# A change to a kernel

A Trainium2 kernel in Tile for eight cores. Each change is traced through the code before it is run; then its result is given, and at the end why.

## The inputs

From the reference program:

~~~python
kernel_name = 'mk_cond_resid_d2_seqx_r2_a6448d'
_drawn_inputs = setup_float32
def setup_float32(seed: int=0):
    np.random.seed(seed)
    _w = jnp.asarray
    def _rec_inputs():
        import jax
        import jax.numpy as jnp
        _rk = jax.random.key(0)
        x = -0.000125 + 0.9999 * jax.random.normal(jax.random.fold_in(_rk, 1), (64, 128, 512), jnp.float32)
        _lenS = 128 - jax.random.randint(jax.random.fold_in(_rk, 7), (64,), 0, max(1, 128 // 4) + 1, jnp.int32)
        _lenS2 = 128 - jax.random.randint(jax.random.fold_in(_rk, 8), (64,), 0, max(1, 128 // 4) + 1, jnp.int32)
        cond_1024 = -0.00493535 + 1.00056 * jax.random.normal(jax.random.fold_in(_rk, 11), (64, 512), jnp.float32)
        return (x, cond_1024)
    x, cond_1024 = _rec_inputs()
    def _L0_cond_setup():
        import jax, jax.numpy as jnp
        import numpy as np
        import math
        D = 512
        H = 512
        key = jax.random.key(0)
        k1, k2, k3, k4 = jax.random.split(key, 4)
        x = jax.random.normal(k1, (64, 256, D), dtype=jnp.float32)
        h0 = jax.random.normal(k2, (64, H), dtype=jnp.float32)
        Wx = jax.random.normal(k3, (D, 4 * H), dtype=jnp.float32) / math.sqrt(D)
        Wh = jax.random.normal(k4, (H, 4 * H), dtype=jnp.float32) / math.sqrt(H)
        b = jnp.zeros((4 * H,), dtype=jnp.float32)
        return {'x': x, 'h0': h0, 'Wx': Wx, 'Wh': Wh, 'b': b}
    _L0_cond_all = _L0_cond_setup()
    _L0_cond_in = {k: v for k, v in _L0_cond_all.items() if k in ('Wx', 'Wh', 'b')}
    del _L0_cond_all
    def _L1_cond_setup():
        import jax, jax.numpy as jnp
        import numpy as np
        import math
        N, T, D, H = (128, 256, 512, 512)
        key = jax.random.key(0)
        k1, k2, k3, k4 = jax.random.split(key, 4)
        x = jax.random.normal(k1, (N, T, D), dtype=jnp.float32)
        h0 = jax.random.normal(k2, (N, H), dtype=jnp.float32)
        Wx = jax.random.normal(k3, (D, H), dtype=jnp.float32) / math.sqrt(D)
        Wh = jax.random.normal(k4, (H, H), dtype=jnp.float32) / math.sqrt(H)
        b = jnp.zeros((H,), dtype=jnp.float32)
        return {'x': x, 'h0': h0, 'Wx': Wx, 'Wh': Wh, 'b': b}
    _L1_cond_all = _L1_cond_setup()
    _L1_cond_in = {k: v for k, v in _L1_cond_all.items() if k in ('Wx', 'Wh', 'b')}
    del _L1_cond_all
    return {'x': x, 'cond_1024': cond_1024, 'L0_cond_Wx': _L0_cond_in['Wx'], 'L0_cond_Wh': _L0_cond_in['Wh'], 'L0_cond_b': _L0_cond_in['b'], 'L1_cond_Wx': _L1_cond_in['Wx'], 'L1_cond_Wh': _L1_cond_in['Wh'], 'L1_cond_b': _L1_cond_in['b']}
def setup_float32(seed=0):
    import zlib
    import numpy as np
    out = dict(_drawn_inputs(seed))
    spreads = {'L0_cond_b': (0.0, 0.1), 'L1_cond_b': (0.0, 0.1)}
    factors = {}
    for name, (base, spread) in spreads.items():
        noise = np.random.default_rng([zlib.crc32(name.encode()), seed]).standard_normal(out[name].shape)
        drawn = base * np.exp(spread * noise) if base else spread * noise
        out[name] = jnp.asarray(drawn.astype(out[name].dtype))
    for name, factor in factors.items():
        out[name] = (out[name] * factor).astype(out[name].dtype)
    return out
def setup_inputs():
    return {k: jnp.asarray(v).astype(jnp.bfloat16) for k, v in setup_float32(0).items()}
~~~

## The kernel

This version passes the check below.

~~~python
import concourse.bass as bass
import concourse.tile as tile
from concourse import mybir
from concourse.libnrt import ArmIdentity
from concourse.masks import make_identity
from concourse.replica_groups import get_dma_mask_from_physical
BF = mybir.dt.bfloat16
F32 = mybir.dt.float32
ACT = mybir.ActivationFunctionType
ALU = mybir.AluOpType
ENG = mybir.EngineType
T = 128
D = 512
KT = D // 128
NS = 7
SR = 9
NB = 10
BT = 64
TC = 8
SEND = [16, 16, 16, 15, 15, 8, 8, 7, 6, 5, 4, 3, 2, 2, 1, 1, 1, 1, 1]
NQ = 8
I_, F_, O_, G_ = 0, 512, 1024, 1536
HW = 30
COLS = {"fA": F_, "iA": I_, "gA": G_, "oA": O_, "fB": F_ + 256, "iB": I_ + 256, "gB": G_ + 256, "oB": O_ + 256}
GROUPS = [("iA", "oB"), ("fA", "gB"), ("gA",), ("iB",), ("oA",), ("fB",)]
CAP = [12, 12, 24, 24, 24, 24]
COVER = [3, 8, 5, 10, 11, 16]
PW = 480
def make_plan():
    seq = [(0, 3), (2, 2), (1, 3), (3, 2), (4, 1), (2, 2), (0, 2), (5, 1), (1, 3), (3, 2), (4, 2)]
    singles = [2, 5, 3, 4]
    n = 0
    t = sum(w for _, w in seq)
    while t < T:
        for g, w in ((0, 3), (None, 2), (1, 3), (None, 2), (None, 2)):
            if g is None:
                g = singles[n % 4]
                n += 1
            seq.append((g, w))
            t += w
    ends, t = [], 0
    for g, w in seq:
        ends.append((g, t, t + w))
        t += w
    plan = []
    for x, (g, t0, e) in enumerate(ends):
        if e >= T:
            continue
        later = [e2 for g2, _, e2 in ends[x + 1:] if g2 == g]
        n = min(later + [T]) - e
        assert n <= CAP[g]
        plan.append((g, t0, e, n))
    for g in range(len(GROUPS)):
        assert COVER[g] == min(e for g2, _, e, _ in plan if g2 == g)
    return plan
def input_shard_spec():
    return {}
def load_w(eng, w, d, g):
    eng.dma_start(out=w[:, :, g:g + D], in_=d[:, g:g + D].rearrange("(k p) n -> p k n", p=128))
def starts_of(sizes):
    out, t = [], 0
    for n in sizes:
        out.append(t)
        t += n
    assert t == T
    return out
def rnn_body(tc, ins, outs, recv, rsem, psum, sb, ident):
    nc = tc.nc
    out = outs[0]
    cond = ins["cond_1024"]
    x_w, h_w, b_w = ins["L1_cond_Wx"], ins["L1_cond_Wh"], ins["L1_cond_b"]
    wx = sb.tile([128, KT, D], BF, name="r_wx")
    wh = sb.tile([128, KT, D], BF, name="r_wh")
    brow = sb.tile([128, 128], BF, name="r_brow")
    cnd = sb.tile([BT, D], BF, name="r_cnd")
    nc.vector.memset(brow[:], 0.0)
    nc.sync.dma_start(out=cnd[:], in_=cond[:, :])
    nc.sync.dma_start(out=brow[0:KT, :], in_=b_w[:].rearrange("(m p) -> m p", p=128))
    nc.sync.dma_start(out=wx[:], in_=x_w[:, :].rearrange("(k p) n -> p k n", p=128))
    nc.scalar.dma_start(out=wh[:], in_=h_w[:, :].rearrange("(k p) n -> p k n", p=128))
    NC = NS * NB
    cps = psum.tile([128, KT, 128], BF, name="cps", tag="tp", bufs=2)
    for k in range(KT):
        nc.tensor.transpose(cps[:, k, 0:BT], cnd[:, k * 128:(k + 1) * 128], ident[0:BT, 0:BT])
    h = sb.tile([128, KT, NC], BF, name="r_h0")
    cc = cps[:]
    for k in range(KT):
        nc.vector.tensor_copy(out=h[:, k, :].rearrange("p (s b) -> p s b", s=NS),
                              in_=bass.AP(cc.tensor, cc.offset + k * 128, [list(cc.ap[0]), [SR, NS], [1, NB]]))
    chunk_of = {}
    for c, (s, n) in enumerate(zip(starts_of(SEND), SEND)):
        for j in range(n):
            chunk_of[s + j] = (c, j)
    with tc.sbuf_pool(name="r_rot", bufs=4) as rot, tc.manual_schedule(
        engines={ENG.PE, ENG.Activation, ENG.DVE, ENG.Pool}
    ):
        zs = {}
        def proj(t):
            c, j = chunk_of[t]
            if j == 0:
                with tc.tile_critical(done={(rsem[c], NS * NQ): [recv[c][:]]}):
                    nc.tensor.wait_ge(rsem[c], NS * NQ, synchronizes=[nc.tensor.lower_ap(recv[c][:])])
            z = psum.tile([128, KT, NC], F32, name="r_z", tag="z", bufs=4)
            nc.tensor.matmul(z[:].rearrange("p m n -> p (m n)"), lhsT=brow[:],
                             rhs=ident[:, 0:KT].unsqueeze(2).to_broadcast([128, KT, NC]),
                             start=True, stop=False, skip_group_check=True)
            for m in range(KT):
                for k in range(KT):
                    nc.tensor.matmul(z[:, m, :].rearrange("p (s b) -> p s b", s=NS),
                                     lhsT=wx[:, k, m * 128:(m + 1) * 128], rhs=recv[c][:, :, k, j, :],
                                     start=False, stop=False, skip_group_check=True)
            zs[t] = z
        groups = []
        for s, n in zip(starts_of(SEND), SEND):
            t = s
            while t < s + n:
                w = 2 if t + 1 < s + n else 1
                groups.append((t, w, t + w == s + n))
                t += w
        group_of = {t + i: (gi, i) for gi, (t, w, _) in enumerate(groups) for i in range(w)}
        oT, osb = {}, {}
        def finish(gi):
            t, w, last = groups[gi]
            c = chunk_of[t][0]
            s, n = starts_of(SEND)[c], SEND[c]
            o = oT.pop(gi)
            tp = psum.tile([128, KT, 128], BF, name="tp", tag="tp", bufs=2)
            for k in range(KT):
                nc.tensor.transpose(tp[0:w * BT, k, :], o[:, k, 0:w, :].rearrange("p i b -> p (i b)"), ident[:])
            if c not in osb:
                osb[c] = rot.tile([128, (n + 1) // 2, D], BF, name="o_sb", tag="o_sb", bufs=3)
            q = (t - s) // 2
            nc.vector.tensor_copy(out=osb[c][0:w * BT, q, :], in_=tp[0:w * BT, :, :].rearrange("p k d -> p (k d)"))
            if last:
                for i in range(2):
                    m = (n + 1 - i) // 2
                    if m:
                        nc.sync.dma_start(
                            out=out[:, s + i:s + i + 2 * m - 1:2, :],
                            in_=osb[c][i * BT:(i + 1) * BT, 0:m, :])
        proj(0)
        done = 0
        for t in range(T):
            z = zs.pop(t)
            for m in range(KT):
                for k in range(KT):
                    nc.tensor.matmul(z[:, m, :], lhsT=wh[:, k, m * 128:(m + 1) * 128], rhs=h[:, k, :],
                                     start=False, stop=(k == KT - 1), skip_group_check=True)
            h = rot.tile([128, KT, NC], BF, name="r_h", tag="r_h")
            nc.scalar.activation(h[:], z[:], ACT.Tanh)
            gi, i = group_of[t]
            if gi not in oT:
                oT[gi] = rot.tile([128, KT, 2, BT], BF, name="oT", tag="oT")
            c, j = chunk_of[t]
            nc.vector.tensor_tensor(out=oT[gi][:, :, i, 0:NS * SR].rearrange("p k (s b) -> p k s b", s=NS),
                                    in0=h[:].rearrange("p k (s b) -> p k s b", s=NS)[:, :, :, 0:SR],
                                    in1=recv[c][:, :, :, j, 0:SR].rearrange("p s k b -> p k s b"), op=ALU.add)
            nc.gpsimd.tensor_tensor(out=oT[gi][:, :, i, NS * SR], in0=h[:, :, NC - 1],
                                    in1=recv[c][:, NS - 1, :, j, SR], op=ALU.add)
            if done < gi:
                finish(done)
                done += 1
            if t + 1 < T:
                proj(t + 1)
        while done < len(groups):
            finish(done)
            done += 1
def lstm_body(tc, ins, recv, rsem, psum, sb, ident, pid, wx, wh, brow):
    nc = tc.nc
    x, cond = ins["x"], ins["cond_1024"]
    pid = nc.s_assert_within(pid, 1, NS, skip_runtime_bounds_check_because="this arm runs on cores 1 to 7 only")
    row = (pid - 1) * SR
    nch = T // TC
    T0 = 2 * TC
    x0 = sb.tile([NB * TC, T0 // TC, D], BF, name="x0")
    cnd = sb.tile([NB, D], BF, name="cnd")
    for c in range(T0 // TC):
        nc.sync.dma_start(out=x0[:, c, :], in_=x[bass.ds(row, NB), c * TC:(c + 1) * TC, :])
    nc.gpsimd.dma_start(out=cnd[:], in_=cond[bass.ds(row, NB), :])
    load_w(nc.scalar, wx, ins["L0_cond_Wx"], O_)
    load_w(nc.scalar, wh, ins["L0_cond_Wh"], I_)
    load_w(nc.sync, wh, ins["L0_cond_Wh"], G_)
    load_w(nc.sync, wh, ins["L0_cond_Wh"], O_)
    load_w(nc.sync, wx, ins["L0_cond_Wx"], F_)
    load_w(nc.sync, wh, ins["L0_cond_Wh"], F_)
    xr = sb.tile([128, KT, NB, T], BF, name="xr")
    for b in range(NB):
        nc.sync.dma_start_transpose(out=xr[:, :, b, :],
                                    in_=x[bass.ds(row + b, 1), :, :].rearrange("o t d -> (o t) d"))
    FG = [sb.tile([128, KT, NB], F32, name=f"FG{i}") for i in range(2)]
    IG = [sb.tile([128, KT, NB, 2], F32, name=f"IG{i}") for i in range(2)]
    GV = [sb.tile([128, KT, NB, 2], F32, name=f"GV{i}") for i in range(2)]
    for tl in IG + GV[0:1]:
        nc.vector.memset(tl[:], 0.0)
    hz = sb.tile([128, T + 1, KT, HW], BF, name="hz")
    nc.vector.memset(hz[:, 0:4].rearrange("p t k w -> p (t k w)").bitcast(F32), 0.0)
    sstart = starts_of(SEND)
    send_of = {}
    for c, (s, n) in enumerate(zip(sstart, SEND)):
        for j in range(n):
            send_of[s + j] = (c, j)
    def send(c, xs):
        for arm in tc.SwitchCoreId([ENG.Pool], n=128):
            rank = arm.logical % 8
            if rank == 0:
                continue
            dst = PA[arm.logical - rank]
            mask = get_dma_mask_from_physical(arm.pa.phys, dst.phys)
            bits = [i for i in range(16) if mask >> i & 1][:NQ]
            nc.gpsimd.remote_dma(recv[c][:, rank - 1].rearrange("p k t b -> p (k t b)"),
                                 xs[:].rearrange("p k t b -> p (k t b)"),
                                 remote_sem=rsem[c], local_sem=None, pid=dst.pnc, routing_id=dst.rid,
                                 dma_engine_mask=sum(1 << i for i in bits))
    with tc.sbuf_pool(name="rot", bufs=3) as rot, tc.manual_schedule(
        engines={ENG.PE, ENG.Activation, ENG.DVE, ENG.Pool}
    ):
        xT = sb.tile([128, KT, T, NB], BF, name="xT")
        cbank = psum.tile([128, 512], F32, name="cbank", tag="kc")
        CC = [cbank[:, i * KT * NB * 2:(i + 1) * KT * NB * 2].rearrange("p (k b i) -> p k b i", k=KT, b=NB)
              for i in range(2)]
        nc.vector.memset(cbank[:, 0:2 * KT * NB * 2], 0.0)
        def transpose_x(c, extra):
            xps = psum.tile([128, KT + 1, 128], BF, name="xps", tag="k6")
            for k in range(KT):
                nc.tensor.transpose(xps[:, k, 0:NB * TC], x0[:, c, k * 128:(k + 1) * 128], ident[0:NB * TC, 0:NB * TC])
            extra(xps[:, KT, :])
            nc.vector.tensor_copy(out=xT[:, :, c * TC:(c + 1) * TC, :].rearrange("p k t b -> p k b t"),
                                  in_=xps[:, 0:KT, 0:NB * TC].rearrange("p k (b t) -> p k b t", b=NB))
            return xps[:, KT, :]
        bias = sb.tile([128, 16], F32, name="bias")
        bps = transpose_x(0, lambda p: nc.tensor.transpose(p[:, 0:16], brow[0:16, :], ident[0:16, 0:16]))
        nc.vector.tensor_copy(out=bias[:], in_=bps[:, 0:16])
        def load_xt(c):
            nc.gpsimd.tensor_copy(out=xT[:, :, c * TC:(c + 1) * TC, :],
                                  in_=xr[:, :, :, c * TC:(c + 1) * TC].rearrange("p k b t -> p k t b"))
        def open_bank(n):
            return psum.tile([128, 512], F32, name=f"z{n}", tag=f"k{n}")
        where = {}
        def first_bias(gr, z):
            idn = ident[:]
            r = [COLS[name] // 128 for name in GROUPS[gr]]
            nc.tensor.matmul(z[:, 0:PW], lhsT=brow[:],
                             rhs=bass.AP(idn.tensor, idn.offset + r[0],
                                         [list(idn.ap[0]), [r[-1] - r[0], len(r)], [1, 2], [0, CAP[gr] * NB]]),
                             start=True, stop=False, skip_group_check=True)
        def put_bias(gr, z, half, n):
            bt = bias[:]
            ms = CAP[gr] * NB
            if len(GROUPS[gr]) == 2:
                r, q, w = COLS[GROUPS[gr][half]] // 128, 2 * half, 2
            else:
                r, q, w = COLS[GROUPS[gr][0]] // 128 + half, half, 1
            nc.vector.tensor_copy(
                out=bass.AP(z.tensor, z.offset + q * ms, [list(z.ap[0]), [ms, w], [1, n * NB]]),
                in_=bass.AP(bt.tensor, bt.offset + r, [list(bt.ap[0]), [1, w], [0, n * NB]]))
        def proj_ops(gr, z, b, n, parts=(0, 1)):
            ops = []
            for p, name in enumerate(GROUPS[gr]):
                if p not in parts:
                    continue
                for m in range(2):
                    for k in range(KT):
                        def mm(cl=COLS[name] + m * 128, q=(2 * p + m) * CAP[gr] * NB, k=k):
                            nc.tensor.matmul(z[:, q:q + n * NB], lhsT=wx[:, k, cl:cl + 128],
                                             rhs=xT[:, k, b:b + n, :].rearrange("p t b -> p (t b)"),
                                             start=False, stop=False, skip_group_check=True)
                        ops.append(mm)
            return ops
        def run(ops):
            for op in ops:
                op()
        def move(gr, z, b):
            for p, name in enumerate(GROUPS[gr]):
                where[name] = (z, 2 * p * CAP[gr] * NB, CAP[gr] * NB, b)
        banks = [open_bank(n)[:] for n in range(len(GROUPS))]
        for gr in range(len(GROUPS)):
            first_bias(gr, banks[gr])
            move(gr, banks[gr], 0)
        run(proj_ops(2, banks[2], 0, COVER[2]))
        run(proj_ops(1, banks[1], 0, COVER[1], (1,)))
        def h0(p):
            for k in range(KT):
                nc.tensor.transpose(p[:, k * 16:k * 16 + NB], cnd[:, k * 128:(k + 1) * 128], ident[0:NB, 0:NB])
        cps = transpose_x(1, h0)
        nc.vector.tensor_copy(out=hz[:, 0, :, 0:NB],
                              in_=cps[:, 0:KT * 16].rearrange("p (k b) -> p k b", k=KT)[:, :, 0:NB])
        for gr in (0, 4, 3):
            run(proj_ops(gr, banks[gr], 0, COVER[gr]))
        spare = open_bank(6)[:]
        first_bias(0, spare)
        plan = make_plan()
        loads = {3: 2, 6: 3, 9: 4}
        for c in range(5, nch):
            loads[TC * c - 24] = c
        loaded = T0
        nxt, total = [], 0
        for t in range(T):
            c, j = divmod(t, TC)
            if plan and plan[0][2] == t:
                gr = plan.pop(0)[0]
                assert not nxt
                move(gr, spare, t)
                spare, banks[gr] = banks[gr], spare
            if plan and plan[0][1] == t:
                gr, _, b, n = plan[0]
                assert b + n <= loaded
                nxt = proj_ops(gr, spare, b, n)
                total = len(nxt)
            def rec(name, ks, ms=(0, 1)):
                if name[0] == "f" and t == 0:
                    return
                z, q, w, b = where[name]
                for m in ms:
                    cl = COLS[name] + m * 128
                    o = bass.AP(z.tensor, z.offset + q + m * w + (t - b) * NB, [list(z.ap[0]), [1, HW]])
                    for k in ks:
                        nc.tensor.matmul(o, lhsT=wh[:, k, cl:cl + 128], rhs=hz[:, t, k, :],
                                         start=False, stop=(k == KT - 1), skip_group_check=True)
            f, i, g = FG[t % 2], IG[t % 2], GV[t % 2]
            cn, cp = CC[t % 2], CC[(t + 1) % 2]
            so = rot.tile([128, KT, NB], F32, name="so", tag="so")
            th = rot.tile([128, KT, NB], F32, name="th", tag="th")
            S = {"A": slice(0, 2), "B": slice(2, 4)}
            def zv(name):
                z, q, w, b = where[name]
                return bass.AP(z.tensor, z.offset + q + (t - b) * NB, [list(z.ap[0]), [w, 2], [1, NB]])
            gates = {}
            def fgate(q):
                if t == 0:
                    return
                s = S[q]
                nc.scalar.activation(f[:, s], zv("f" + q), ACT.Sigmoid)
                nc.vector.tensor_tensor(out=g[:, s, :, 1], in0=f[:, s], in1=cp[:, s, :, 1], op=ALU.mult)
            def igate(q):
                nc.scalar.activation(i[:, S[q], :, 1], zv("i" + q), ACT.Sigmoid)
            def ggate(q):
                last = nc.scalar.activation(g[:, S[q], :, 0], zv("g" + q), ACT.Tanh)
                gates[q] = last.ins.name
            def scan(q):
                s = S[q]
                wait = nc.vector.engine_nop()
                tc.add_manual_dep(wait.ins, gates[q],
                                  mybir.DependencyInfo(mybir.DependencyClass.Sync, mybir.DependencyReason.DATA),
                                  reason="gates")
                nc.vector.tensor_tensor_scan(
                    cn[:, s].rearrange("p m b i -> p (m b i)"), i[:, s].rearrange("p m b i -> p (m b i)"),
                    g[:, s].rearrange("p m b i -> p (m b i)"), 0.0, ALU.mult, ALU.add)
            def ogate(q):
                nc.scalar.activation(so[:, S[q]], zv("o" + q), ACT.Sigmoid)
            def thc(q):
                nc.scalar.activation(th[:, S[q]], cn[:, S[q], :, 1], ACT.Tanh)
            def hout(q):
                nc.vector.tensor_tensor(out=hz[:, t + 1, S[q], 0:NB], in0=so[:, S[q]], in1=th[:, S[q]], op=ALU.mult)
            lo, hi = (0, 1), (2, 3)
            for name in ("fA", "iA", "gA", "fB", "iB"):
                rec(name, lo)
            rec("gB", lo, (0,))
            rec("fA", hi)
            fgate("A")
            rec("iA", hi)
            igate("A")
            rec("gA", hi)
            ggate("A")
            scan("A")
            rec("fB", hi)
            fgate("B")
            rec("iB", hi)
            igate("B")
            rec("oA", lo + hi)
            ogate("A")
            thc("A")
            hout("A")
            rec("gB", hi, (0,))
            rec("gB", lo + hi, (1,))
            ggate("B")
            scan("B")
            if t in loads:
                load_xt(loads[t])
                loaded = TC * (loads[t] + 1)
            rec("oB", lo + hi)
            ogate("B")
            if t == 0:
                run(proj_ops(1, banks[1], 0, COVER[1], (0,)))
                run(proj_ops(5, banks[5], 0, COVER[5]))
            if nxt:
                _, w0, w1, _ = plan[0]
                keep = total - total * (t + 1 - w0) // (w1 - w0)
                while len(nxt) > keep:
                    nxt.pop(0)()
            thc("B")
            hout("B")
            for x, (gr, w0, w1, n) in enumerate(plan[:2]):
                if t + 1 == w0:
                    z = banks[plan[0][0]]
                    put_bias(gr, z, 0, n)
                    if w1 == w0 + 1:
                        put_bias(gr, z, 1, n)
                elif t == w0 and t > 0 and w1 > w0 + 1:
                    put_bias(gr, spare, 1, n)
            if t + 4 <= T:
                nc.vector.memset(hz[:, t + 4].rearrange("p k w -> p (k w)").bitcast(F32), 0.0)
            sc, sj = send_of[t]
            if sj == 0:
                xs = rot.tile([128, KT, SEND[sc], NB], BF, name="xs", tag="xs")
            for s in S.values():
                nc.gpsimd.tensor_tensor(out=xs[:, s, sj, :], in0=hz[:, t + 1, s, 0:NB], in1=xT[:, s, t, :],
                                        op=ALU.add)
            if sj == SEND[sc] - 1:
                send(sc, xs)
PA = {}
for _k in range(128):
    _a = ArmIdentity(_k, n=128)
    PA[_a.logical] = _a.pa
def kernel(tc, ins, outs):
    nc = tc.nc
    pid = nc.partition_id()
    rsem = [tc.alloc_semaphore(f"rsem{c}") for c in range(len(SEND))]
    with tc.sbuf_pool(name="sb", bufs=1) as sb:
        recv = [sb.tile([128, NS, KT, n, NB], BF, name=f"recv{c}") for c, n in enumerate(SEND)]
        wx = sb.tile([128, KT, 4 * D], BF, name="wx")
        wh = sb.tile([128, KT, 4 * D], BF, name="wh")
        brow = sb.tile([128, 128], BF, name="brow")
        nc.vector.memset(brow[:], 0.0)
        load_w(nc.sync, wx, ins["L0_cond_Wx"], I_)
        nc.gpsimd.dma_start(out=brow[0:16, :], in_=ins["L0_cond_b"][:].rearrange("(m p) -> m p", p=128))
        load_w(nc.scalar, wx, ins["L0_cond_Wx"], G_)
        ident = sb.tile([128, 128], BF, name="ident")
        make_identity(nc, ident[:])
        with tc.If(pid == 0) as cmp:
            with tc.psum_pool(name="psr", bufs=1) as psum, tc.sbuf_pool(name="sbr", bufs=1) as sbr:
                rnn_body(tc, ins, outs, recv, rsem, psum, sbr, ident)
        with cmp.Else():
            with tc.psum_pool(name="psl", bufs=1) as psum, tc.sbuf_pool(name="sbl", bufs=1) as sbl:
                lstm_body(tc, ins, recv, rsem, psum, sbl, ident, pid, wx, wh, brow)
~~~

## The check

Each version is built for the chip and then run in the instruction-level simulator with its race detector on. The run must end, and the outputs must be finite and agree with the reference within bounds. A version can fail by a data race, a semaphore race, a deadlock, NaN or inf, wrong values, a read of memory that it has not written, or a refusal by the build. The simulator fills memory that was never written with NaN and refuses most reads of bytes that still belong to an earlier tile. Tile gives a tile its slot at its first write; tiles of one tag take their slots in the order in which the code first writes them, while other ready work may be reordered; a deadlock over slots is found when the kernel is built.

## Change 1, to the kernel above

~~~diff
--- before.py
+++ after.py
@@ -22,22 +22,16 @@
 I_, F_, O_, G_ = 0, 512, 1024, 1536
 HW = 30
 COLS = {"fA": F_, "iA": I_, "gA": G_, "oA": O_, "fB": F_ + 256, "iB": I_ + 256, "gB": G_ + 256, "oB": O_ + 256}
-GROUPS = [("iA", "oB"), ("fA", "gB"), ("gA",), ("iB",), ("oA",), ("fB",)]
-CAP = [12, 12, 24, 24, 24, 24]
-COVER = [3, 8, 5, 10, 11, 16]
+GROUPS = [("iB", "oB"), ("iA", "gB"), ("fA", "oA"), ("gA",), ("fB",)]
+CAP = [12, 12, 12, 24, 24]
+COVER = [2, 4, 7, 9, 14]
 PW = 480
 def make_plan():
-    seq = [(0, 3), (2, 2), (1, 3), (3, 2), (4, 1), (2, 2), (0, 2), (5, 1), (1, 3), (3, 2), (4, 2)]
-    singles = [2, 5, 3, 4]
+    seq = [(0, 2), (1, 2), (2, 3), (3, 2), (0, 3), (4, 2), (1, 2), (2, 3), (3, 2)]
     n = 0
-    t = sum(w for _, w in seq)
-    while t < T:
-        for g, w in ((0, 3), (None, 2), (1, 3), (None, 2), (None, 2)):
-            if g is None:
-                g = singles[n % 4]
-                n += 1
-            seq.append((g, w))
-            t += w
+    while sum(w for _, w in seq) < T:
+        seq += [(0, 3), (1, 3), (2, 3), (4 - n % 2, 3)]
+        n += 1
     ends, t = [], 0
     for g, w in seq:
         ends.append((g, t, t + w))
@@ -215,12 +209,14 @@
         engines={ENG.PE, ENG.Activation, ENG.DVE, ENG.Pool}
     ):
         xT = sb.tile([128, KT, T, NB], BF, name="xT")
-        cbank = psum.tile([128, 512], F32, name="cbank", tag="kc")
-        CC = [cbank[:, i * KT * NB * 2:(i + 1) * KT * NB * 2].rearrange("p (k b i) -> p k b i", k=KT, b=NB)
-              for i in range(2)]
-        nc.vector.memset(cbank[:, 0:2 * KT * NB * 2], 0.0)
+        CC = {}
+        for q in "AB":
+            cb = psum.tile([128, 512], F32, name="c" + q, tag="kc" + q)
+            nc.vector.memset(cb[:, 0:4 * NB * 2], 0.0)
+            CC[q] = [cb[:, i * 2 * NB * 2:(i + 1) * 2 * NB * 2].rearrange("p (k b i) -> p k b i", k=2, b=NB)
+                     for i in range(2)]
         def transpose_x(c, extra):
-            xps = psum.tile([128, KT + 1, 128], BF, name="xps", tag="k6")
+            xps = psum.tile([128, KT + 1, 128], BF, name="xps", tag="k5")
             for k in range(KT):
                 nc.tensor.transpose(xps[:, k, 0:NB * TC], x0[:, c, k * 128:(k + 1) * 128], ident[0:NB * TC, 0:NB * TC])
             extra(xps[:, KT, :])
@@ -276,7 +272,7 @@
         for gr in range(len(GROUPS)):
             first_bias(gr, banks[gr])
             move(gr, banks[gr], 0)
-        run(proj_ops(2, banks[2], 0, COVER[2]))
+        run(proj_ops(3, banks[3], 0, COVER[3]))
         run(proj_ops(1, banks[1], 0, COVER[1], (1,)))
         def h0(p):
             for k in range(KT):
@@ -284,14 +280,15 @@
         cps = transpose_x(1, h0)
         nc.vector.tensor_copy(out=hz[:, 0, :, 0:NB],
                               in_=cps[:, 0:KT * 16].rearrange("p (k b) -> p k b", k=KT)[:, :, 0:NB])
-        for gr in (0, 4, 3):
-            run(proj_ops(gr, banks[gr], 0, COVER[gr]))
-        spare = open_bank(6)[:]
+        run(proj_ops(1, banks[1], 0, COVER[1], (0,)))
+        run(proj_ops(0, banks[0], 0, COVER[0]))
+        run(proj_ops(2, banks[2], 0, COVER[2], (1,)))
+        spare = open_bank(5)[:]
         first_bias(0, spare)
         plan = make_plan()
-        loads = {3: 2, 6: 3, 9: 4}
-        for c in range(5, nch):
-            loads[TC * c - 24] = c
+        loads = {3: 2, 6: 3, 9: 4, 12: 5}
+        for c in range(6, nch):
+            loads[TC * c - 32] = c
         loaded = T0
         nxt, total = [], 0
         for t in range(T):
@@ -303,7 +300,7 @@
                 spare, banks[gr] = banks[gr], spare
             if plan and plan[0][1] == t:
                 gr, _, b, n = plan[0]
-                assert b + n <= loaded
+                assert b + n <= loaded, (b, n, loaded)
                 nxt = proj_ops(gr, spare, b, n)
                 total = len(nxt)
             def rec(name, ks, ms=(0, 1)):
@@ -317,7 +314,7 @@
                         nc.tensor.matmul(o, lhsT=wh[:, k, cl:cl + 128], rhs=hz[:, t, k, :],
                                          start=False, stop=(k == KT - 1), skip_group_check=True)
             f, i, g = FG[t % 2], IG[t % 2], GV[t % 2]
-            cn, cp = CC[t % 2], CC[(t + 1) % 2]
+            cn, cp = ({q: CC[q][i % 2] for q in CC} for i in (t, t + 1))
             so = rot.tile([128, KT, NB], F32, name="so", tag="so")
             th = rot.tile([128, KT, NB], F32, name="th", tag="th")
             S = {"A": slice(0, 2), "B": slice(2, 4)}
@@ -330,7 +327,7 @@
                     return
                 s = S[q]
                 nc.scalar.activation(f[:, s], zv("f" + q), ACT.Sigmoid)
-                nc.vector.tensor_tensor(out=g[:, s, :, 1], in0=f[:, s], in1=cp[:, s, :, 1], op=ALU.mult)
+                nc.vector.tensor_tensor(out=g[:, s, :, 1], in0=f[:, s], in1=cp[q][:, :, :, 1], op=ALU.mult)
             def igate(q):
                 nc.scalar.activation(i[:, S[q], :, 1], zv("i" + q), ACT.Sigmoid)
             def ggate(q):
@@ -343,12 +340,12 @@
                                   mybir.DependencyInfo(mybir.DependencyClass.Sync, mybir.DependencyReason.DATA),
                                   reason="gates")
                 nc.vector.tensor_tensor_scan(
-                    cn[:, s].rearrange("p m b i -> p (m b i)"), i[:, s].rearrange("p m b i -> p (m b i)"),
+                    cn[q].rearrange("p m b i -> p (m b i)"), i[:, s].rearrange("p m b i -> p (m b i)"),
                     g[:, s].rearrange("p m b i -> p (m b i)"), 0.0, ALU.mult, ALU.add)
             def ogate(q):
                 nc.scalar.activation(so[:, S[q]], zv("o" + q), ACT.Sigmoid)
             def thc(q):
-                nc.scalar.activation(th[:, S[q]], cn[:, S[q], :, 1], ACT.Tanh)
+                nc.scalar.activation(th[:, S[q]], cn[q][:, :, :, 1], ACT.Tanh)
             def hout(q):
                 nc.vector.tensor_tensor(out=hz[:, t + 1, S[q], 0:NB], in0=so[:, S[q]], in1=th[:, S[q]], op=ALU.mult)
             lo, hi = (0, 1), (2, 3)
@@ -380,8 +377,8 @@
             rec("oB", lo + hi)
             ogate("B")
             if t == 0:
-                run(proj_ops(1, banks[1], 0, COVER[1], (0,)))
-                run(proj_ops(5, banks[5], 0, COVER[5]))
+                run(proj_ops(2, banks[2], 0, COVER[2], (0,)))
+                run(proj_ops(4, banks[4], 0, COVER[4]))
             if nxt:
                 _, w0, w1, _ = plan[0]
                 keep = total - total * (t + 1 - w0) // (w1 - w0)
~~~

### Trace

1. The diff, hunk by hunk.
   - `GROUPS`, `CAP`, `COVER`, `make_plan`: six gate groups become five, three pairs and two singles, with a new window sequence. This touches the PSUM bank layout and the bounds.
   - `cbank` (tag `kc`) becomes two tiles, tags `kcA` and `kcB`. `xps` moves from tag `k6` to `k5`.
   - Early projection: `proj_ops(2, ...)` becomes `proj_ops(3, banks[3], 0, COVER[3])`, ahead of `transpose_x(1, h0)`. It reads `xT`.
   - After `transpose_x(1, h0)`: group 1 part 0, group 0, group 2 part 1. The spare becomes `open_bank(5)`. `loads` is changed.
   - The assert gains a message.
   - `cn`, `cp` become dicts by half; `fgate`, `scan`, `thc` index them.
   - At `t == 0`: group 2 part 0 and group 4 are projected.

2. Bank count. Tags `kcA`, `kcB`, `k0` to `k4` and `k5` make eight banks, and PSUM has 8 banks of 2 KiB per partition, as the Trainium skill's PSUM page states. `xps` takes 5*128*2 = 1280 bytes, within one bank. Tag `k5` is first written by the two `xps` tiles, then by the spare. The last use of the second `xps` (the `hz[:, 0, :, 0:NB]` copy from `cps`) is written before `first_bias(0, spare)`, so the slot is free in order. This fits.

3. Plan. The starting sequence has widths 2+2+3+2+3+2+2+3+2 = 21; nine rounds of 12 reach 129. First ends: group 0 at 2, group 1 at 4, group 2 at 7, group 3 at 9, group 4 at 14. These equal `COVER`.
   - Group 0 ends 2, 12, 24, 36: n = 10, 12, 12, within 12.
   - Group 1 ends 4, 16, 27, 39: 12, 11, 12. Group 2 ends 7, 19, 30, 42: 12, 11, 12.
   - Group 3 ends 9, 21, 45, 69, 93, 117: 12, 24, 24, 24, 24, then 11.
   - Group 4 ends 14, 33, 57, 81, 105: 19, 24, 24, 24, 23. The window ending at 129 is skipped.
   Neither assert in `make_plan` fires.

4. Do loads keep up with `assert b + n <= loaded`? It starts at 16. Window at t=0 needs 12; t=2 needs 4+12 = 16, equal; t=4 needs 19 against 24; t=7 needs 21 against 32; t=12 needs 33 against 40; t=19 needs 45 against 56 (chunk 6 at 16); t=30 needs 57 against 64; t=42 needs 69 against 80; t=90 needs 117 against 128 (chunk 15 at 88). The assert holds throughout.

5. Bias and projection order. Every width is at least 2, so `put_bias(..., 1, n)` follows step `w0`. In step `w0` a pair of width 2 runs 8 of 16 matmuls, exactly part 0; width 3 runs 5. A single of width 2 runs 4 of 8, exactly m=0; width 3 runs 2. No matmul of half 1 precedes its bias. At t=0 the spare has its whole bias from `first_bias(0, spare)`, and `plan[0]` is group 0. For the new pairs, `first_bias` steps are 10-2 = 8, 14-0 = 14 and 8-4 = 4, each inside the identity's 128 columns.

6. Accumulation bits. `first_bias` uses `start=True` and sets bits on columns 0 to 479; the PSUM page says VectorE writes leave the bits alone, so later projections add to `put_bias` values. `rec` writes 30 columns; its farthest reach is 240+230+30 = 500, within 512, and its extra 20 columns carry zeros. The layout question closes.

7. Cell state. Each `cb` memset covers 4*10*2 = 80 columns; the two views take 40 each, so all 80 are written first. `scan` passes 2*10*2 = 40 elements for `cn[q]`, `i` and `g` alike. `fgate` has one PSUM input, `cp[q]`, so the limit of one PSUM tensor input on VectorE holds. The generator's `i` and `q` are local to it and do not replace the gate tile `i`.

8. Early projections: is every `xT` byte written when read? The writer is `transpose_x(c, ...)`, with `out=xT[:, :, c * TC:(c + 1) * TC, :]` and `TC = 8`.
   - `transpose_x(0, ...)` has written times 0 to 7.
   - Next comes `run(proj_ops(3, banks[3], 0, COVER[3]))`, with `COVER[3] = 9`. Its operand is `rhs=xT[:, k, b:b + n, :]`, that is times 0 to 8, 90 columns.
   - Then `proj_ops(1, banks[1], 0, COVER[1], (1,))` reads times 0 to 3.
   - Only then does `cps = transpose_x(1, h0)` write times 8 to 15.
   Time 8 has no writer before the group 3 matmuls.

9. Could another line cover time 8 or reorder it? `xT` has no memset. `load_xt` starts with chunk 2 and runs inside the loop. The matmuls are written before `transpose_x(1, h0)`, and its copy into times 8 to 15 is a later write that overlaps their read, so dependency tracking holds the write behind the read instead of supplying it. In the earlier code the two early calls used `COVER[2] = 5` and `COVER[1] = 8`, both within the eight written times. Here 9 exceeds 8 by one time, ten columns for each k. The simulator's fill there is NaN; it lands in bank 3 columns 80 to 89 and 320 to 329, which `ggate("A")` reads at t=8 on every sending core, since group 3 is first replaced at t=9.

10. Remaining initial projections. Group 1 part 0 (`iA`), group 0 (`iB`, `oB`) and group 2 part 1 (`oA`) run after chunk 1 exists. `fA` and `fB` are projected in step 0 after `ogate("B")`, before their first use at t=1; group 4 reads times 0 to 13, all written. Nothing else is short.

11. Weighing. Banks, plan, loads, biases and cell state close. The group 3 projection reads `xT` time 8 before any write on every schedule, on seven cores, before the time loop starts. The NaN that could later appear is a consequence of that read, so the forecast ranks the unwritten read first.

Verdict before the run: it reads memory that it has not written, or goes out of bounds (chance of passing: 3 in 100).

### Result

The version read memory that it had not written, or went out of bounds.

~~~text
concourse.bass_interp.WorkerFailure: Worker process crashed during simulation: 2 (exit code 1), 3 (exit code 1), 4 (exit code 1), 5 (exit code 1), 6 (exit code 1), 7 (exit code 1), 8 (exit code 1)
Worker 2 raised RuntimeError: Attempt to read data for sbuf tensor xT_5689 (id: 260) accessed memory that's partially uninitialized
(The other workers' errors are in this exception's `raised`, and on stderr.)
~~~

## Trying a fix

Step 8 found it: `run(proj_ops(3, banks[3], 0, COVER[3]))` reads nine times of `xT`, the tensor named in worker 2's message, with eight written. The call belongs after `transpose_x(1, h0)`; the other call left before it reads four, and `COVER` stays intact.

~~~diff
--- before.py
+++ after.py
@@ -273,5 +273,4 @@
             first_bias(gr, banks[gr])
             move(gr, banks[gr], 0)
-        run(proj_ops(3, banks[3], 0, COVER[3]))
         run(proj_ops(1, banks[1], 0, COVER[1], (1,)))
         def h0(p):
@@ -281,4 +280,5 @@
         nc.vector.tensor_copy(out=hz[:, 0, :, 0:NB],
                               in_=cps[:, 0:KT * 16].rearrange("p (k b) -> p k b", k=KT)[:, :, 0:NB])
+        run(proj_ops(3, banks[3], 0, COVER[3]))
         run(proj_ops(1, banks[1], 0, COVER[1], (0,)))
         run(proj_ops(0, banks[0], 0, COVER[0]))
~~~

The group 3 matmuls now follow the copy that writes times 8 to 15, and 9 is within 16. The other projections before the loop reach at most time 6, and group 4 in step 0 reaches 13. Bank 3 already has its bias and is first read in step 0, after the moved call. No tile or bank is added. The remaining risk is a second fault in the new plan or cell halves that the early stop hid. Chance of passing: 90 in 100.

The patched version passed the check.

The pass confirms that the call placed after `transpose_x(1, h0)` closes the unwritten read; the patched version was not run on a chip. The patch cures the fault and keeps the change's groups, windows and `COVER`. It gives up projecting group 3 before chunk 1 is copied. Another place is `proj_ops`: with a column offset, times 0 to 7 could stay early and time 8 follow the copy.

## Why change 1 failed

The rule comes from the check: an ordinary matmul may not read memory that nothing has written yet. Before the change, the early calls read 5 and 8 times (`COVER[2]`, `COVER[1]`), which chunk 0 covered.

A chip would be harmed by the code's order: the matmul would take whatever bytes lie at time 8, and that result would enter `gA` at t=8 on the seven sending cores. Not run.

The trace in hindsight. Steps 8 and 9 decided it and hold: the first set `COVER[3] = 9` beside the eight times of chunk 0, and the second excluded any other writer and any reordering that could supply the bytes. The NaN reaching `ggate("A")` was not run, because the read was refused first. Layout, windows, loads and cell state are supported by the patched version, which passed with all of those lines unchanged.

To carry over. When a change reorders or resizes start-up projections, compare each call's column count with the chunks already copied at that point in the code, as here `COVER[3]` against `TC`.
